# A change to a kernel

A Trainium2 kernel in raw Bass for eight cores. Each change is traced through the code before it is run; then its result is given, and at the end why.

## The inputs

From the reference program:

~~~python
kernel_name = 'mk_prb_d1_jaxref_1024_c130fe'
def setup_inputs(seed: int = 0):
    np.random.seed(seed)
    _w = jnp.asarray
    def _L0_attn_setup():
        import jax, jax.numpy as jnp
        import numpy as np
        import math
        DIM = 1024
        THETA = 10000.0
        def rope_cos_sin(seq_len, dim, dtype=jnp.float32):
            inv = 1.0 / THETA ** (jnp.arange(0, dim, 2, dtype=jnp.float32) / dim)
            t = jnp.arange(seq_len, dtype=jnp.float32)
            ang = jnp.outer(t, inv)
            return (jnp.cos(ang).astype(dtype), jnp.sin(ang).astype(dtype))
        def apply_rotary(x, cos, sin):
            B, S, D = x.shape
            xr = x[..., 0::2]
            xi = x[..., 1::2]
            or_ = xr * cos - xi * sin
            oi_ = xr * sin + xi * cos
            return jnp.stack([or_, oi_], axis=-1).reshape(B, S, D)
        key = jax.random.key(seed)
        ks = jax.random.split(key, 5)
        B, S, D = (4, 2048, DIM)
        x = jax.random.normal(ks[0], (B, S, D), dtype=jnp.float32)
        s = 1.0 / math.sqrt(D)
        wq = jax.random.normal(ks[1], (D, D), dtype=jnp.float32) * s
        wk = jax.random.normal(ks[2], (D, D), dtype=jnp.float32) * s
        wv = jax.random.normal(ks[3], (D, D), dtype=jnp.float32) * s
        wo = jax.random.normal(ks[4], (D, D), dtype=jnp.float32) * s
        return {'x': x, 'wq': wq, 'wk': wk, 'wv': wv, 'wo': wo}
    _L0_attn_in = _L0_attn_setup()
    def _L0_ffn_setup():
        import jax, jax.numpy as jnp
        import numpy as np
        HIDDEN = 1024
        N_ROUTED = 16
        N_SHARED = 2
        TOP_K = 2
        MID_R = HIDDEN // 4
        MID_S = HIDDEN // 2
        key = jax.random.key(seed)
        ks = jax.random.split(key, 8)
        s = 0.02
        return {'x': jax.random.normal(ks[0], (2, 1024, HIDDEN), dtype=jnp.float32), 'router_w': jax.random.normal(ks[1], (HIDDEN, N_ROUTED), dtype=jnp.float32) * s, 'wg_r': jax.random.normal(ks[2], (N_ROUTED, HIDDEN, MID_R), dtype=jnp.float32) * s, 'wu_r': jax.random.normal(ks[3], (N_ROUTED, HIDDEN, MID_R), dtype=jnp.float32) * s, 'wd_r': jax.random.normal(ks[4], (N_ROUTED, MID_R, HIDDEN), dtype=jnp.float32) * s, 'wg_s': jax.random.normal(ks[5], (N_SHARED, HIDDEN, MID_S), dtype=jnp.float32) * s, 'wu_s': jax.random.normal(ks[6], (N_SHARED, HIDDEN, MID_S), dtype=jnp.float32) * s, 'wd_s': jax.random.normal(ks[7], (N_SHARED, MID_S, HIDDEN), dtype=jnp.float32) * s}
    _L0_ffn_in = _L0_ffn_setup()
    _d = {
        "L0_attn_x": _L0_attn_in["x"],
        "L0_attn_wq": _L0_attn_in["wq"],
        "L0_attn_wk": _L0_attn_in["wk"],
        "L0_attn_wv": _L0_attn_in["wv"],
        "L0_attn_wo": _L0_attn_in["wo"],
        "L0_ffn_router_w": _L0_ffn_in["router_w"],
        "L0_ffn_wg_r": _L0_ffn_in["wg_r"],
        "L0_ffn_wu_r": _L0_ffn_in["wu_r"],
        "L0_ffn_wd_r": _L0_ffn_in["wd_r"],
        "L0_ffn_wg_s": _L0_ffn_in["wg_s"],
        "L0_ffn_wu_s": _L0_ffn_in["wu_s"],
        "L0_ffn_wd_s": _L0_ffn_in["wd_s"],
    }
    _x0 = _d["L0_attn_x"]
    _d["L0_attn_x"] = jax.random.normal(jax.random.fold_in(jax.random.key(seed), 1), (8, 4096, 1024), dtype=_x0.dtype)
    del _x0
    return _d
~~~

## The kernel

This version passes the check below. Parts that the changes do not touch are left out, as marked.

~~~python
import math
from contextlib import ExitStack
import numpy as np
import ml_dtypes
import concourse.bass as bass
import concourse.mybir as mybir
from concourse.bass_utils import run_bass_kernel_spmd
F32 = mybir.dt.float32
BF16 = mybir.dt.bfloat16
I32 = mybir.dt.int32
AF = mybir.ActivationFunctionType
ALU = mybir.AluOpType
AX = mybir.AxisListType
BFNP = ml_dtypes.bfloat16
S = 4096
D = 1024
NCH = 8
NE = 16
MID_R = 256
NTT = S // 512
NTOK = S // 128
NRT = 2 * S // 128 + NE - 1
SCALE = 1.0 / 32.0
EPS_LN = 1e-5
EPS_RT = 1e-9
C_ZERO, C_NHALF, C_DESC, C_ROW, C_K, C_T, C_TOK, C_P = 0, 1, 2, 18, 34, 66, 145, 177
NCST = 178
XV, REG, KEEP, END = 16512, 90240, 223360, 229344
class Chain:
    def __init__(self, eng, sem):
        self.eng, self.sem, self.n = eng, sem, 0
    def step(self, inst):
        inst.then_inc(self.sem, 1)
        self.n += 1
    def hold(self):
        self.eng.wait_ge(self.sem, self.n)
def first_plan():
    p = [("N", 0), ("N", 1), ("T", 0), ("N", 2), ("T", 1), ("N", 3), ("T", 2), ("N", 4), ("T", 3),
# ... lines 39 to 65 left out
def build():
    nc = bass.Bass("TRN2", target_bir_lowering=False)
    root = ExitStack()
    def din(name, shape, dt):
        return nc.dram_tensor(name, shape, dt, kind="ExternalInput").ap()
    def dscr(name, shape, dt):
        return nc.dram_tensor(name, shape, dt).ap()
# ... lines 73 to 87 left out
    out_d = nc.dram_tensor("out", [S + 128, D], F32, kind="ExternalOutput").ap()
# ... lines 89 to 91 left out
    def sem(stack, name):
        return stack.enter_context(nc.semaphore(name))
    def sems(stack, name, n):
        return [sem(stack, "%s%d" % (name, i)) for i in range(n)]
    slab = root.enter_context(nc.sbuf_tensor("slab", [128, END - XV], mybir.dt.uint8))
    class Area:
        def __init__(self, at, end):
            self.at, self.end = at, end
        def take(self, name, cols, dt):
            size = -(-cols * (2 if dt == BF16 else 4) // 32) * 32
            t = nc.alloc_sbuf_tensor_at(name, [128, cols], dt, offset=self.at)
            self.at += size
            assert self.at <= self.end, (name, self.at, self.end)
            return t
    keep = Area(KEEP, END)
    sqr = keep.take("squaresS", 3 * 128, BF16)
    ident, ltri, ones = sqr[:, 0:128], sqr[:, 128:256], sqr[:, 256:384]
# ... lines 109 to 116 left out
    small = keep.take("smallS", 64, F32)
    nc.const_aps.register(F32, 0.0, cst[:, C_ZERO:C_ZERO + 1])
    xv = nc.alloc_sbuf_tensor_at("xvS", [128, 9 * 4096], BF16, offset=XV)
    pall = root.enter_context(nc.psum_tensor("pall", [128, 4096], F32))
    def bank(b):
        return pall[:, b * 512:(b + 1) * 512]
    def bank16(b):
        return bank(b).bitcast(BF16)
    def xnt(tt, c):
        o = (tt + 1) * 4096 + c * 512
        return xv[:, o:o + 512]
    def run_block(tensor, vector, scalar, sync, gpsimd):
        with nc.Block() as block:
            block.tensor(tensor)
            block.vector(vector)
            block.scalar(scalar)
            block.sync(sync)
            block.gpsimd(gpsimd)
    wa_at, wb_at, wvo_at = REG + 65536, REG + 81920, REG + 98304
    stage_at, base_at = REG + 114688, REG + 126976
    def sb_at(name, cols, dt, at):
        return nc.alloc_sbuf_tensor_at(name, [128, cols], dt, offset=at)
# ... lines 139 to 141 left out
    def phase_s():
# ... lines 143 to 156 left out
        def xb(g):
            return g if g < 8 else 8 + g % 3
        def xrb(g):
            return g if g < 8 else 8 + g % 2
# ... lines 161 to 273 left out
        def scalar(act):
            act.wait_ge(s_c, 32)
            act.activation(small[:, 60:61], cst[:, C_ZERO:C_ZERO + 1], AF.Tanh)
            for p in plan:
# ... lines 278 to 286 left out
                elif p[0] == "T":
# ... lines 288 to 291 left out
                    act.copy(xv[:, o:o + 4096].rearrange("p (c t) -> p c t", c=NCH)[
                        :, :, (g % 4) * 128:(g % 4) * 128 + 128],
                        bank16(b).rearrange("p (c t) -> p c t", c=NCH)).then_inc(s_tev, 1)
                elif p[0] == "GU":
                    q = gu_no[p[1:]]
# ... lines 297 to 301 left out
                elif p[0] == "DN":
                    for h in range(2):
                        d = 8 * p[1] + 2 * p[2] + h
                        act.wait_ge(s_dn, d + 1)
                        if d >= 3:
                            act.wait_ge(s_st[d % 3], 16 * (d // 3))
                        act.copy(dst[d % 3][:, :], bank(6 + h)).then_inc(s_dne, 1)
                elif p[0] == "RT" and p[1] == 3:
                    act.wait_ge(s_lm, 1)
                    act.activation(t1[:, :], t1[:, :], AF.Exp)
                    act.activation(v32[3][:, :], v32[3][:, :], AF.Exp).then_inc(s_ex, 1)
        def vector(dve):
            own = Chain(dve, s_own)
            def do(inst):
                own.step(inst)
                own.hold()
            def over_t(v):
                return v.rearrange("p (t o) -> p t o", o=1).to_broadcast([128, NTOK, NE])
            def over_e(v):
                return v.rearrange("p (o e) -> p o e", o=1).to_broadcast([128, NTOK, NE])
            def te(a):
                return a[:, :].rearrange("p (t e) -> p t e", e=NE)
            desc = cst[:, C_DESC:C_DESC + NE]
            tok1 = cst[:, C_TOK:C_TOK + NTOK]
            def best(src, one, m):
                do(dve.reduce_max(m, te(src), AX.X))
                do(dve.tensor_tensor(te(t1), te(src), over_t(m), ALU.is_ge))
                do(dve.tensor_tensor(te(t1), te(t1), over_e(desc), ALU.mult))
                do(dve.reduce_max(v32[2][:, :], te(t1), AX.X))
                do(dve.tensor_tensor(te(one), te(t1), over_t(v32[2][:, :]), ALU.is_equal))
            def route(k):
                own.hold()
                if k == 0:
                    dve.wait_ge(s_norm, NTOK)
                    dve.wait_ge(s_tp, NTOK)
                    dve.wait_ge(s_xst[8], 16 * 12)
                    dve.wait_ge(s_xst[9], 16 * 12)
# ... lines 339 to 402 left out
                else:
                    tb = tabl[:, :].rearrange("p (t c) -> p t c", c=2)
                    do(dve.memset(tabl[:, :], 0))
                    dve.tensor_copy(tb[:, :, 0], cst[:, C_ROW:C_ROW + 1].to_broadcast([128, NRT])
                                    ).then_inc(s_pads, 1)
            sb_et = rs.take("s_et", NRT, F32)
            same = rs.take("s_same", NRT, F32)
            for p in plan:
                if p[0] == "N":
                    g = p[1]
                    s, xx = stat[g % 3], xs[xb(g)]
                    dve.wait_ge(s_x[xb(g)], 16 * (1 if g < 8 else (g - 8) // 3 + 1))
                    if g >= 3:
                        dve.wait_ge(s_norm, g - 2)
                    own.hold()
                    own.step(dve.bn_stats(s[:, 0:6], xx[:, 0:512]))
                    own.step(dve.bn_stats(s[:, 6:12], xx[:, 512:1024]))
                    own.hold()
                    own.step(dve.bn_aggr(s[:, 12:14], s[:, 0:12].rearrange("p (a b) -> p a b", a=2)))
                    own.hold()
                    own.step(dve.tensor_scalar(s[:, 14:15], s[:, 13:14], EPS_LN, None, ALU.add))
                    dve.tensor_scalar(s[:, 15:16], s[:, 12:13], -1.0, None, ALU.mult).then_inc(s_stat, 1)
                elif p[0] == "R":
                    g, n = p[1], b1_no[p]
                    dve.wait_ge(s_b1, n + 1)
                    dve.tensor_copy(lg[:, g * NE:g * NE + NE], bank(1)[:, 0:NE]).then_inc(s_b1e, 1)
                elif p[0] == "F":
                    k, n = p[1], b1_no[p]
                    dve.wait_ge(s_b1, n + 1)
                    dve.tensor_copy(wvo[:, (k // 2) * D + (k % 2) * 512:(k // 2) * D + (k % 2) * 512 + 512],
                                    bank(1)).then_inc(s_b1e, 1)
                elif p[0] == "GU":
                    tt, m = p[1:]
                    q = gu_no[p[1:]]
                    b = 2 + 2 * (q % 2)
                    dve.wait_ge(s_th, q + 1)
                    own.step(dve.scalar_tensor_tensor(th[q % 2][:, :], th[q % 2][:, :], 1.0, bank(b),
                                                      ALU.add, ALU.mult))
                    if tt >= 2 and m == 0:
                        dve.wait_ge(s_dn, 8 * (tt - 1))
                    dve.wait_ge(s_u, q + 1)
                    own.hold()
                    dve.scalar_tensor_tensor(hs[tt % 2][:, m * 512:m * 512 + 512], th[q % 2][:, :], 0.5,
                                             bank(b + 1), ALU.mult, ALU.mult).then_inc(s_h, 1)
                elif p[0] == "RT":
                    if p[1] == 0:
                        dve.wait_ge(s_b1e, NB1)
                    route(p[1])
        def gpsimd(gp):
            pn = 0
            def shared(m):
                gp.dma_start(wg[:, m * 1024:(m + 1) * 1024], wgs_d[m]).then_inc(s_w[m], 16)
                gp.dma_start(wu[:, m * 1024:(m + 1) * 1024], wus_d[m]).then_inc(s_w[m], 16)
            shared(0)
            gp.dma_start(rw[:, :], rw_d).then_inc(s_c2, 16)
            for p in plan:
                if p[0] == "N":
# ... lines 460 to 467 left out
                    gp.wait_ge(s_pown, pn)
                    gp.tensor_tensor(s[:, 17:18], s[:, 15:16], s[:, 16:17], ALU.mult).then_inc(s_pow, 1)
                    if g in (1, 3, 5):
                        shared((g + 1) // 2)
                elif p[0] == "GU":
                    tt, m = p[1:]
                    q = gu_no[p[1:]]
                    if tt == 0 and m + 4 < NCH:
                        if q:
                            gp.wait_ge(s_g, q)
                        shared(m + 4)
                    elif tt == 1 and m < 4:
                        gp.wait_ge(s_g, q)
                        for k in range(2 * m, 2 * m + 2):
                            gp.dma_start(wd[:, k * 1024:(k + 1) * 1024], wds_d[k]).then_inc(s_wd, 16)
                    elif tt in (2, 3):
                        gp.wait_ge(s_g, q)
                        if q == gu_no[2, 0]:
                            gp.wait_ge(s_tp, 8)
                            for i in range(8):
                                gp.wait_ge(s_xst[i], 16)
                        to, of, done = (wv, wv_d, s_wv) if tt == 2 else (wo, wo_d, s_wo)
                        gp.dma_start(to[:, m * D:(m + 1) * D], of[:, m * D:(m + 1) * D]).then_inc(done, 16)
                    elif tt in (6, 7):
                        gp.wait_ge(s_g, q)
                        if q == gu_no[6, 0]:
                            gp.wait_ge(s_b1, b1_no["F", 15] + 1)
                        to, of = (wk, wk_d) if tt == 6 else (wq, wq_d)
                        gp.dma_start(to[:, m * D:(m + 1) * D], of[:, m * D:(m + 1) * D]).then_inc(s_kq, 16)
            gp.dma_start(xn_d[S:S + 128, :], zero_d).then_inc(s_zero, 16)
# ... lines 498 to 503 left out
        def sync(sp):
            def load(g):
                sp.dma_start(xs[xb(g)][:, :], x_d[g * 128:g * 128 + 128, :]).then_inc(s_x[xb(g)], 16)
# ... lines 507 to 511 left out
            for p in plan:
                if p[0] == "N":
                    g = p[1]
                    sp.wait_ge(s_norm, g + 1)
                    if 8 <= g + 3 < NTOK:
                        load(g + 3)
                    sp.dma_start(xn_d[g * 128:g * 128 + 128, :], xr[xrb(g)][:, :]
                                 ).then_inc(s_xst[xrb(g)], 16)
                elif p[0] == "DN":
                    tt, j = p[1:]
                    for h in range(2):
# ... lines 523 to 534 left out
        st.close()
    kall = sb_at("kallS", NTT * 4096, BF16, REG)
    q_first = sb_at("q_first", NCH * 128, BF16, lg_at)
    s_q = sems(root, "ql", 2)
    def phase_pa():
        tab = [sb_at("p_tab%d" % i, 1536, F32, stage_at + 6144 * i) for i in range(2)]
        rot = sb_at("p_rot", 1024, F32, base_at)
        qst = sb_at("p_qst", 1024, BF16, base_at + 4096)
        s_tab, s_qst = sems(root, "p_tab", 2), sem(root, "p_qst")
        s_pair, s_rope, s_v, s_ve = sem(root, "p_pair"), sem(root, "p_rope"), sem(root, "p_v"), sem(root, "p_ve")
        s_own, s_slot, s_back = sem(root, "p_own"), sem(root, "p_slot"), sem(root, "p_back")
        NI = NTT * 4
        pairs = ((0, 1), (2, 3), (6, 7))
        def values(pe, i):
            tt, c = i // 4, i % 4
            for h in range(2):
                v = 2 * i + h
                if v >= 2:
                    pe.wait_ge(s_ve, v - 1)
                for d in range(NCH):
                    mm = pe.matmul(bank(4 + h), xnt(tt, d)[:, c * 128:c * 128 + 128],
                                   wvo[:, d * D + h * 512:d * D + h * 512 + 512],
                                   start=(d == 0), stop=(d == NCH - 1))
                mm.then_inc(s_v, 1)
        def tensor_p(pe):
            for i in range(NI):
                tt, c = i // 4, i % 4
                for kind, w in enumerate((wk, wq)):
# ... lines 563 to 571 left out
                if i >= 1:
                    values(pe, i - 1)
            values(pe, NI - 1)
        def scalar_p(act):
            for i in range(NI):
                for h in range(2):
                    act.wait_ge(s_v, 2 * i + h + 1)
                    act.copy(xv[:, i * 1024 + h * 512:i * 1024 + h * 512 + 512], bank(4 + h)
                             ).then_inc(s_ve, 1)
        def vector_p(dve):
            own = Chain(dve, s_own)
            for i in range(NI):
                tt, c = i // 4, i % 4
                tb = tab[i % 2]
                dve.wait_ge(s_tab[i % 2], 16 * (i // 2 + 1))
                for kind in range(2):
                    u = 2 * i + kind
                    b = pairs[u % 3][0] * 512
                    if kind == 0:
                        o = tt * 4096 + c * 512
                        re, im = kall[:, o:o + 512], kall[:, o + 2048:o + 2560]
                    else:
                        re, im = qst[:, 0:512], qst[:, 512:1024]
                        if i >= 1:
                            dve.wait_ge(s_qst, 32 * i)
                    dve.wait_ge(s_pair, u + 1)
                    if u >= 1:
                        dve.wait_ge(s_rope, u)
                    own.step(dve.tensor_mul(rot[:, :], pall[:, b:b + 1024], tb[:, 0:1024]))
                    own.hold()
                    own.step(dve.tensor_sub(re, rot[:, 0:512], rot[:, 512:1024]))
                    own.hold()
                    own.step(dve.tensor_mul(rot[:, :], pall[:, b:b + 1024], tb[:, 512:1536]))
                    own.hold()
                    dve.tensor_add(im, rot[:, 0:512], rot[:, 512:1024]).then_inc(s_rope, 1)
        def gpsimd_p(gp):
            for n in range(64):
                gp.wait_ge(s_pair, 3 * n // 4 + 1)
                gp.indirect_dma_start(slot_d, bass.IndirectOffsetOnAxis(ap=sidx[:, n:n + 1], axis=0),
                                      rec[:, 2 * n:2 * n + 2], None).then_inc(s_slot, 16)
            gp.wait_ge(s_slot, 16 * 64)
            gp.dma_start(tabl[:, :], slot_d.rearrange("(p t) c -> p (t c)", t=NRT)).then_inc(s_back, 16)
            gp.wait_ge(s_back, 16)
        def sync_p(sp):
            def table(i):
                sp.dma_start(tab[i % 2][:, :], tab_d[i]).then_inc(s_tab[i % 2], 16)
            table(0)
            table(1)
            for i in range(NI):
                tt, c = i // 4, i % 4
                sp.wait_ge(s_rope, 2 * i + 2)
                if i + 2 < NI:
                    table(i + 2)
                for half in range(2):
                    col = (c + 4 * half) * 128
                    sp.dma_start(q_d[4 * tt:4 * tt + 4, :, col:col + 128].rearrange("t p q -> p t q"),
                                 qst[:, half * 512:half * 512 + 512].rearrange("p (t q) -> p t q", t=4)
                                 ).then_inc(s_qst, 16)
                if i == 3:
                    sp.wait_ge(s_qst, 32 * 4)
                    sp.dma_start(q_first[:, :], q_d[0]).then_inc(s_q[0], 16)
        ar = Area(REG + 65536, KEEP)
        sc = ar.take("a_sc", S, F32)
        pr = ar.take("a_pr", S, BF16)
        qb = [q_first, ar.take("a_q1", NCH * 128, BF16)]
        ob = ar.take("a_o", D, F32)
        wgu = [ar.take("a_wgu%d" % i, 2 * NCH * MID_R, BF16) for i in range(2)]
        wdb = [ar.take("a_wd%d" % i, 2 * D, BF16) for i in range(2)]
        xg = [ar.take("a_xg%d" % i, D, BF16) for i in range(2)]
        xgt = ar.take("a_xgt", D, BF16)
        ta = ar.take("a_t", MID_R, F32)
        hh = ar.take("a_h", MID_R, BF16)
        ht = ar.take("a_ht", MID_R, BF16)
        ys = Area(XV + 8 * 8192, REG)
        yb = [ys.take("a_y%d" % i, D, F32) for i in range(2)]
        pt = [ar.take("a_pt%d" % i, 512, BF16) for i in range(3)]
        mx = small[:, 0:8]
        nmx = [small[:, 8 + i:9 + i] for i in range(2)]
        lp = [small[:, 12 + 4 * i:16 + 4 * i] for i in range(2)]
        rl = [small[:, 20 + i:21 + i] for i in range(2)]
        s_x, s_acc = sem(root, "a_xl"), sem(root, "a_acc")
        s_xg, s_wg, s_wd = sems(root, "a_xgl", 2), sems(root, "a_wgl", 2), sems(root, "a_wdl", 2)
        s_qk, s_se, s_mx, s_exp = sem(root, "a_qk"), sem(root, "a_se"), sem(root, "a_mx"), sem(root, "a_exp")
        s_t, s_te, s_av, s_oe, s_rl = sem(root, "a_t_"), sem(root, "a_te"), sem(root, "a_av"), sem(root, "a_oe"), sem(root, "a_rl")
        s_r1, s_r1e, s_r2, s_th, s_h = sem(root, "a_r1"), sem(root, "a_r1e"), sem(root, "a_r2"), sem(root, "a_th"), sem(root, "a_h_")
        s_r3, s_r3e, s_y, s_ye = sem(root, "a_r3"), sem(root, "a_r3e"), sem(root, "a_y_"), sem(root, "a_ye")
        s_own2 = sem(root, "a_own")
        B0 = 6
        NSTEP = 8 * NTOK + 9
        def stage(n):
            return ((n - B0) // 3, (n - B0) % 3) if n >= B0 else (-1, 0)
        def tensor_a(pe):
            def weigh(k):
                if k == 0:
                    pe.wait_ge(s_ve, 2 * NI)
                pe.wait_ge(s_te, k + 1)
                if k % 8 == 0 and k >= 8:
                    pe.wait_ge(s_oe, k // 8)
                for kc in range(4):
                    for h in range(2):
                        o = (4 * (k % 8) + kc) * 1024 + h * 512
                        mm = pe.matmul(bank(4 + h), pt[k % 3][:, kc * 128:kc * 128 + 128],
                                       xv[:, o:o + 512],
                                       start=(k % 8 == 0 and kc == 0), stop=(k % 8 == 7 and kc == 3))
                mm.then_inc(s_av, 1)
            def turn(k):
                pe.wait_ge(s_exp, 4 * (k // 8) + (k % 8) // 2 + 1)
                if k >= 2:
                    pe.wait_ge(s_te, k - 1)
                for kc in range(4):
                    o = (k % 8) * 512 + kc * 128
                    mm = pe.matmul(bank16(2 + k % 2)[:, kc * 128:kc * 128 + 128], pr[:, o:o + 128],
                                   ident, start=True, stop=True, is_transpose=True)
                mm.then_inc(s_t, 1)
            for n in range(NSTEP):
                i, s = n // 8, n % 8
                if i < NTOK:
                    if s == 0:
                        pe.wait_ge(s_q[i % 2], 16 * (i // 2 + 1))
                    if n == 0:
                        pe.wait_ge(s_rope, 2 * NI)
                    if n >= 2:
                        pe.wait_ge(s_se, n - 1)
                    for c in range(NCH):
                        o = s * 4096 + c * 512
                        mm = pe.matmul(bank(n % 2), qb[i % 2][:, c * 128:c * 128 + 128],
                                       kall[:, o:o + 512], start=(c == 0), stop=(c == NCH - 1))
                    mm.then_inc(s_qk, 1)
                if n >= 9 and n < 8 * NTOK:
                    weigh(n - 9)
                if 8 <= n < 8 * NTOK + 8:
                    turn(n - 8)
                if n >= 8 * NTOK:
                    weigh(n - 9)
                t, what = stage(n)
                if what == 0 and 0 <= t <= NRT:
                    if t >= 1:
                        pe.wait_ge(s_r3e, t)
                        pe.wait_ge(s_wd[(t - 1) % 2], 16 * ((t - 1) // 2 + 1))
                        for m in range(2):
                            mm = pe.matmul(bank(7), ht[:, m * 128:m * 128 + 128],
                                           wdb[(t - 1) % 2][:, m * D:m * D + 512],
                                           start=(m == 0), stop=(m == 1))
                        mm.then_inc(s_y, 1)
                    if t < NRT:
                        pe.wait_ge(s_xg[t % 2], 16 * (t // 2 + 1))
                        for c in range(NCH):
                            mm = pe.matmul(bank16(6)[:, c * 128:c * 128 + 128],
                                           xg[t % 2][:, c * 128:c * 128 + 128], ident,
                                           start=True, stop=True, is_transpose=True)
                        mm.then_inc(s_r1, 1)
                elif what == 1 and 0 <= t <= NRT:
                    if t < NRT:
                        pe.wait_ge(s_wg[t % 2], 16 * (t // 2 + 1))
                        pe.wait_ge(s_r1e, t + 1)
                        if t >= 1:
                            pe.wait_ge(s_ye, 2 * t - 1)
                        for c in range(NCH):
                            mm = pe.matmul(bank(7), xgt[:, c * 128:c * 128 + 128],
                                           wgu[t % 2][:, c * 512:(c + 1) * 512],
                                           start=(c == 0), stop=(c == NCH - 1))
                        mm.then_inc(s_r2, 1)
                    if t >= 1:
                        if t < NRT:
                            pe.wait_ge(s_r1e, t + 1)
                        for m in range(2):
                            mm = pe.matmul(bank(6), ht[:, m * 128:m * 128 + 128],
                                           wdb[(t - 1) % 2][:, m * D + 512:m * D + 1024],
                                           start=(m == 0), stop=(m == 1))
                        mm.then_inc(s_y, 1)
                elif what == 2 and 0 <= t < NRT:
                    pe.wait_ge(s_h, t + 1)
                    if t >= 1:
                        pe.wait_ge(s_ye, 2 * t)
                    for m in range(2):
                        mm = pe.matmul(bank16(6)[:, m * 128:m * 128 + 128], hh[:, m * 128:m * 128 + 128],
                                       ident, start=True, stop=True, is_transpose=True)
                    mm.then_inc(s_r3, 1)
        def scalar_a(act):
            def expo(i, k):
                if k == 0:
                    act.wait_ge(s_mx, i + 1)
                    if i >= 2:
                        act.wait_ge(s_rl, i - 1)
                if i >= 1:
                    act.wait_ge(s_t, 8 * (i - 1) + 2 * k + 2)
                act.activation(pr[:, k * 1024:(k + 1) * 1024], sc[:, k * 1024:(k + 1) * 1024], AF.Exp,
                               bias=nmx[i % 2], accum_out=lp[i % 2][:, k:k + 1]).then_inc(s_exp, 1)
            for n in range(NSTEP):
                i, s = n // 8, n % 8
                t, what = stage(n)
                if s == 0 and 1 <= i <= NTOK:
                    expo(i - 1, 2)
                if s == 1 and 1 <= i <= NTOK:
                    expo(i - 1, 3)
                if what == 0 and 0 <= t <= NRT:
                    if t >= 1:
                        act.wait_ge(s_y, 2 * t - 1)
                        if t >= 3:
                            act.wait_ge(s_acc, 16 * y_done(t - 3))
                        act.copy(yb[(t - 1) % 2][:, 0:512], bank(7)).then_inc(s_ye, 1)
                    if t < NRT:
                        act.wait_ge(s_r1, t + 1)
                        if t >= 1:
                            act.wait_ge(s_r2, t)
                        act.copy(xgt[:, :], bank16(6)).then_inc(s_r1e, 1)
                elif what == 1 and 0 <= t <= NRT:
                    if t < NRT:
                        act.wait_ge(s_r2, t + 1)
                        if t >= 1:
                            act.wait_ge(s_h, t)
                        act.activation(ta[:, :], bank(7)[:, 0:MID_R], AF.Tanh, scale=0.5).then_inc(s_th, 1)
                    if t >= 1:
                        act.wait_ge(s_y, 2 * t)
                        act.copy(yb[(t - 1) % 2][:, 512:1024], bank(6)).then_inc(s_ye, 1)
                if s == 7 and i < NTOK:
                    expo(i, 0)
                    expo(i, 1)
        def vector_a(dve):
            own = Chain(dve, s_own2)
            w_of = tabl[:, :].rearrange("p (t c) -> p t c", c=2)
            for n in range(NSTEP):
                i, s = n // 8, n % 8
                t, what = stage(n)
                if i < NTOK:
                    dve.wait_ge(s_qk, n + 1)
                    if i >= 1:
                        dve.wait_ge(s_exp, 4 * (i - 1) + s // 2 + 1)
                    dve.tensor_scalar(sc[:, s * 512:(s + 1) * 512], bank(n % 2), SCALE, None,
                                      ALU.mult, ALU.max, accum_out=mx[:, s:s + 1]).then_inc(s_se, 1)
                    if s == 7:
                        dve.wait_ge(s_se, n + 1)
                        if i >= 2:
                            dve.wait_ge(s_exp, 4 * (i - 1))
                        dve.reduce_max(nmx[i % 2], mx, AX.X, negate=True).then_inc(s_mx, 1)
                if s == 4 and 1 <= i <= NTOK:
                    dve.wait_ge(s_exp, 4 * i)
                    if i >= 3:
                        dve.wait_ge(s_oe, i - 2)
                    own.step(dve.reduce_sum(rl[(i - 1) % 2], lp[(i - 1) % 2], AX.X))
                    own.hold()
                    dve.reciprocal(rl[(i - 1) % 2], rl[(i - 1) % 2]).then_inc(s_rl, 1)
                if s == 0 and i >= 2:
                    a = i - 2
                    dve.wait_ge(s_av, 8 * a + 8)
                    dve.wait_ge(s_x, 16 * (a + 1))
                    dve.wait_ge(s_rl, a + 1)
                    dve.scalar_tensor_tensor(ob[:, :], pall[:, 4 * 512:6 * 512], rl[a % 2], ob[:, :],
                                             ALU.mult, ALU.add).then_inc(s_oe, 1)
                k = n - 8
                if 0 <= k < 8 * NTOK:
                    dve.wait_ge(s_t, k + 1)
                    if k >= 3:
                        dve.wait_ge(s_av, k - 2)
                    if k == 2:
                        dve.wait_ge(s_qst, 32 * NI)
                    dve.tensor_copy(pt[k % 3][:, :], bank16(2 + k % 2)[:, 0:512]).then_inc(s_te, 1)
                if what == 1 and 0 <= t < NRT:
                    dve.wait_ge(s_th, t + 1)
                    own.step(dve.scalar_tensor_tensor(ta[:, :], ta[:, :], 1.0, bank(7)[:, 0:MID_R],
                                                      ALU.add, ALU.mult))
                    if t >= 1:
                        dve.wait_ge(s_r3, t)
                    own.hold()
                    dve.scalar_tensor_tensor(hh[:, :], ta[:, :], w_of[:, t, 1:2].bitcast(F32),
                                             bank(7)[:, MID_R:2 * MID_R], ALU.mult, ALU.mult
                                             ).then_inc(s_h, 1)
                elif what == 2 and 0 <= t < NRT:
                    dve.wait_ge(s_r3, t + 1)
                    if t >= 1:
                        dve.wait_ge(s_y, 2 * t)
                    dve.tensor_copy(ht[:, :], bank16(6)[:, 0:MID_R]).then_inc(s_r3e, 1)
        added = []
        for n in range(NSTEP):
            t, what = stage(n)
            if n % 8 == 0 and n >= 16:
                added.append(("O", n // 8 - 2))
            if what == 1 and 1 <= t <= NRT:
                added.append(("Y", t - 1))
        def y_done(t):
            return added.index(("Y", t)) + 1
        def o_done(i):
            return added.index(("O", i)) + 1
        def gpsimd_a(gp):
            row_of = tabl[:, :].rearrange("p (t c) -> p t c", c=2)
            def rows(t):
                gp.indirect_dma_start(xg[t % 2][:, :], None, xn_d,
                                      bass.IndirectOffsetOnAxis(ap=row_of[:, t, 0:1], axis=0)
                                      ).then_inc(s_xg[t % 2], 16)
            def gate_up(t):
                gp.indirect_dma_start(wgu[t % 2][:, :], None, wgu_d,
                                      bass.IndirectOffsetOnAxis(ap=widx[:, t:t + 1], axis=0),
                                      bounds_check=last_row, oob_is_err=False).then_inc(s_wg[t % 2], 16)
            def down(t):
                gp.indirect_dma_start(wdb[t % 2][:, :], None, wdr_d,
                                      bass.IndirectOffsetOnAxis(ap=widx[:, t:t + 1], axis=0),
                                      bounds_check=last_row, oob_is_err=False).then_inc(s_wd[t % 2], 16)
            last_row = gp.to_reg(NE * 128 - 1)
            gp.wait_ge(s_v, 2 * NI)
            gp.wait_ge(s_rope, 2 * NI)
            rows(0)
            gate_up(0)
# ... lines 874 to 876 left out
            for n in range(NSTEP):
                t, what = stage(n)
                if n % 8 == 0 and n >= 16:
                    i = n // 8 - 2
                    gp.wait_ge(s_oe, i + 1)
                    if o_done(i) > 1:
                        gp.wait_ge(s_acc, 16 * (o_done(i) - 1))
                    gp.dma_start(out_d[i * 128:i * 128 + 128, :], ob[:, :], accum_op=ALU.add
                                 ).then_inc(s_acc, 16)
                if what == 0 and 0 <= t and t + 2 < NRT:
                    gp.wait_ge(s_r1, t + 1)
                    rows(t + 2)
                if what == 1 and 0 <= t <= NRT:
                    if t + 2 < NRT:
                        gp.wait_ge(s_r2, t + 1)
                        gate_up(t + 2)
                    if t >= 1:
# ... lines 894 to 896 left out
                        gp.indirect_dma_start(
                            out_d, bass.IndirectOffsetOnAxis(ap=row_of[:, t - 1, 0:1], axis=0),
                            yb[(t - 1) % 2][:, :], None, compute_op=ALU.add).then_inc(s_acc, 16)
                    if t + 1 < NRT:
                        if t >= 1:
# ... lines 902 to 904 left out
        def sync_a(sp):
            sp.wait_ge(s_pair, 2 * NI)
            sp.wait_ge(s_qst, 32 * NI)
            sp.dma_start(qb[1][:, :], q_d[1]).then_inc(s_q[1], 16)
            sp.dma_start(ob[:, :], x_d[0:128, :]).then_inc(s_x, 16)
            for i in range(NTOK):
                if i + 2 < NTOK:
                    sp.wait_ge(s_qk, 8 * (i + 1))
                    sp.dma_start(qb[i % 2][:, :], q_d[i + 2]).then_inc(s_q[i % 2], 16)
                if i >= 1:
                    sp.wait_ge(s_acc, 16 * o_done(i - 1))
                    sp.dma_start(ob[:, :], x_d[i * 128:i * 128 + 128, :]).then_inc(s_x, 16)
        def tensor(pe):
            tensor_p(pe)
            tensor_a(pe)
        def vector(dve):
            vector_p(dve)
            vector_a(dve)
        def scalar(act):
            scalar_p(act)
            scalar_a(act)
        def sync(sp):
            sync_p(sp)
            sync_a(sp)
        def gpsimd(gp):
            gpsimd_p(gp)
            gpsimd_a(gp)
        run_block(tensor, vector, scalar, sync, gpsimd)
    phase_s()
    phase_pa()
    root.close()
    return nc
def chunk_major(w):
    C = w.shape[0] // 128
    return np.ascontiguousarray(
        w.reshape(C, 128, w.shape[1]).transpose(1, 0, 2).reshape(128, -1))
# ... lines 941 to 946 left out
    def pieces(w):
        a = w.reshape(2, NCH, 128, 4, 128).transpose(0, 3, 2, 1, 4)
        return np.ascontiguousarray(a.reshape(NCH, 128, NCH * 128))
# ... lines 950 to 962 left out
def host_constants():
    squares = np.concatenate([np.eye(128), np.triu(np.ones((128, 128)), 1), np.ones((128, 128))], axis=1)
    inv = 1.0 / (10000.0 ** (np.arange(0, D, 2, dtype=np.float32) / D))
    ang = np.outer(np.arange(S, dtype=np.float32), inv)
# ... lines 967 to 974 left out
    cst[:, C_T:C_T + NRT] = np.arange(NRT)
    cst[:, C_TOK:C_TOK + NTOK] = np.arange(NTOK) * 128 + np.arange(128)[:, None] + 1
    cst[:, C_P] = np.arange(128)
    return {"cst": cst, "zeros": np.zeros((128, D), np.float32), "squares": squares.astype(BFNP), "tab": np.ascontiguousarray(tab)}
_NC_CACHE = {}
def get_nc():
    if "nc" not in _NC_CACHE:
        _NC_CACHE["nc"] = build()
    return _NC_CACHE["nc"]
# ... lines 984 to 1002 left out
~~~

## The check

Each version is built for the chip and then run in the instruction-level simulator with its race detector on. The run must end, and the outputs must be finite and agree with the reference within bounds. A version can fail by a data race, a semaphore race, a deadlock, NaN or inf, wrong values, a read of memory that it has not written, or a refusal by the build. The simulator fills memory that was never written with NaN and refuses most reads of bytes that still belong to an earlier tile.

## Change 1, to the kernel above

~~~diff
--- before.py
+++ after.py
@@ -644,15 +644,20 @@
         ht = ar.take("a_ht", MID_R, BF16)
         ys = Area(XV + 8 * 8192, REG)
         yb = [ys.take("a_y%d" % i, D, F32) for i in range(2)]
-        pt = [ar.take("a_pt%d" % i, 512, BF16) for i in range(3)]
-        mx = small[:, 0:8]
-        nmx = [small[:, 8 + i:9 + i] for i in range(2)]
-        lp = [small[:, 12 + 4 * i:16 + 4 * i] for i in range(2)]
-        rl = [small[:, 20 + i:21 + i] for i in range(2)]
+        run = ar.take("a_run", 512, F32)
+        top = ar.take("a_top", 128, F32)
+        la = [ar.take("a_l%d" % i, 128, F32) for i in range(2)]
+        ident32 = ar.take("a_ident", 128, F32)
+        one32 = small[:, 0:1]
+        mx = [small[:, 2 + i:3 + i] for i in range(2)]
+        rl = [small[:, 4 + i:5 + i] for i in range(2)]
+        turned, peak, total = bank(3)[:, 0:128], bank(3)[:, 128:256], bank(3)[:, 256:257]
         s_x, s_acc = sem(root, "a_xl"), sem(root, "a_acc")
         s_xg, s_wg, s_wd = sems(root, "a_xgl", 2), sems(root, "a_wgl", 2), sems(root, "a_wdl", 2)
-        s_qk, s_se, s_mx, s_exp = sem(root, "a_qk"), sem(root, "a_se"), sem(root, "a_mx"), sem(root, "a_exp")
-        s_t, s_te, s_av, s_oe, s_rl = sem(root, "a_t_"), sem(root, "a_te"), sem(root, "a_av"), sem(root, "a_oe"), sem(root, "a_rl")
+        s_qk, s_se, s_run, s_exp = sem(root, "a_qk"), sem(root, "a_se"), sem(root, "a_run"), sem(root, "a_exp")
+        s_top, s_tt, s_mx, s_pk, s_sub = sem(root, "a_top"), sem(root, "a_tt"), sem(root, "a_mx"), sem(root, "a_pk"), sem(root, "a_sub")
+        s_av, s_oe, s_la, s_l, s_rl = sem(root, "a_av"), sem(root, "a_oe"), sem(root, "a_la"), sem(root, "a_l"), sem(root, "a_rl")
+        s_id = sem(root, "a_id")
         s_r1, s_r1e, s_r2, s_th, s_h = sem(root, "a_r1"), sem(root, "a_r1e"), sem(root, "a_r2"), sem(root, "a_th"), sem(root, "a_h_")
         s_r3, s_r3e, s_y, s_ye = sem(root, "a_r3"), sem(root, "a_r3e"), sem(root, "a_y_"), sem(root, "a_ye")
         s_own2 = sem(root, "a_own")
@@ -664,25 +669,22 @@
             def weigh(k):
                 if k == 0:
                     pe.wait_ge(s_ve, 2 * NI)
-                pe.wait_ge(s_te, k + 1)
+                pe.wait_ge(s_exp, 4 * (k // 8) + (k % 8) // 2 + 1)
                 if k % 8 == 0 and k >= 8:
                     pe.wait_ge(s_oe, k // 8)
                 for kc in range(4):
                     for h in range(2):
                         o = (4 * (k % 8) + kc) * 1024 + h * 512
-                        mm = pe.matmul(bank(4 + h), pt[k % 3][:, kc * 128:kc * 128 + 128],
+                        mm = pe.matmul(bank(4 + h), pr[:, (k % 8) * 512 + kc * 128:(k % 8) * 512 + kc * 128 + 128],
                                        xv[:, o:o + 512],
                                        start=(k % 8 == 0 and kc == 0), stop=(k % 8 == 7 and kc == 3))
                 mm.then_inc(s_av, 1)
-            def turn(k):
-                pe.wait_ge(s_exp, 4 * (k // 8) + (k % 8) // 2 + 1)
-                if k >= 2:
-                    pe.wait_ge(s_te, k - 1)
-                for kc in range(4):
-                    o = (k % 8) * 512 + kc * 128
-                    mm = pe.matmul(bank16(2 + k % 2)[:, kc * 128:kc * 128 + 128], pr[:, o:o + 128],
-                                   ident, start=True, stop=True, is_transpose=True)
-                mm.then_inc(s_t, 1)
+            def spread(i):
+                pe.wait_ge(s_mx, i + 1)
+                if i >= 1:
+                    pe.wait_ge(s_sub, 4 * i)
+                pe.matmul(peak, mx[i % 2].to_broadcast([128, 128]), ident32[:, :],
+                          start=True, stop=True).then_inc(s_pk, 1)
             for n in range(NSTEP):
                 i, s = n // 8, n % 8
                 if i < NTOK:
@@ -690,19 +692,35 @@
                         pe.wait_ge(s_q[i % 2], 16 * (i // 2 + 1))
                     if n == 0:
                         pe.wait_ge(s_rope, 2 * NI)
-                    if n >= 2:
-                        pe.wait_ge(s_se, n - 1)
-                    for c in range(NCH):
-                        o = s * 4096 + c * 512
-                        mm = pe.matmul(bank(n % 2), qb[i % 2][:, c * 128:c * 128 + 128],
-                                       kall[:, o:o + 512], start=(c == 0), stop=(c == NCH - 1))
+                    if n >= 3:
+                        pe.wait_ge(s_se, n - 2)
+                        pe.wait_ge(s_run, n - 2)
+                    for kc in range(4):
+                        for c in range(NCH):
+                            o = s * 4096 + c * 512 + kc * 128
+                            mm = pe.matmul(bank(n % 3)[:, kc * 128:kc * 128 + 128], kall[:, o:o + 128],
+                                           qb[i % 2][:, c * 128:c * 128 + 128],
+                                           start=(c == 0), stop=(c == NCH - 1))
                     mm.then_inc(s_qk, 1)
-                if n >= 9 and n < 8 * NTOK:
+                if s == 0 and 1 <= i <= NTOK:
+                    spread(i - 1)
+                if n >= 9:
                     weigh(n - 9)
-                if 8 <= n < 8 * NTOK + 8:
-                    turn(n - 8)
-                if n >= 8 * NTOK:
-                    weigh(n - 9)
+                if s == 7 and i < NTOK:
+                    pe.wait_ge(s_top, i + 1)
+                    if i >= 1:
+                        pe.wait_ge(s_mx, i)
+                    else:
+                        pe.wait_ge(s_id, 2)
+                    pe.matmul(turned, top[:, :], ident32[:, :], start=True, stop=True, is_transpose=True
+                              ).then_inc(s_tt, 1)
+                if s == 7 and 1 <= i <= NTOK:
+                    pe.wait_ge(s_la, 2 * i)
+                    if i >= 2:
+                        pe.wait_ge(s_rl, i - 1)
+                    for h in range(2):
+                        mm = pe.matmul(total, la[h][:, :], one32, start=(h == 0), stop=(h == 1))
+                    mm.then_inc(s_l, 1)
                 t, what = stage(n)
                 if what == 0 and 0 <= t <= NRT:
                     if t >= 1:
@@ -749,16 +767,21 @@
                     mm.then_inc(s_r3, 1)
         def scalar_a(act):
             def expo(i, k):
-                if k == 0:
-                    act.wait_ge(s_mx, i + 1)
-                    if i >= 2:
-                        act.wait_ge(s_rl, i - 1)
+                act.wait_ge(s_sub, 4 * i + k + 1)
                 if i >= 1:
-                    act.wait_ge(s_t, 8 * (i - 1) + 2 * k + 2)
+                    act.wait_ge(s_av, 8 * (i - 1) + 2 * k + 2)
+                    act.wait_ge(s_la, 2 * (i - 1) + k // 2 + 1)
                 act.activation(pr[:, k * 1024:(k + 1) * 1024], sc[:, k * 1024:(k + 1) * 1024], AF.Exp,
-                               bias=nmx[i % 2], accum_out=lp[i % 2][:, k:k + 1]).then_inc(s_exp, 1)
+                               scale=SCALE).then_inc(s_exp, 1)
             for n in range(NSTEP):
                 i, s = n // 8, n % 8
+                if s == 0 and 1 <= i <= NTOK:
+                    expo(i - 1, 0)
+                if i < NTOK:
+                    act.wait_ge(s_qk, n + 1)
+                    act.copy(sc[:, s * 512:(s + 1) * 512], bank(n % 3)).then_inc(s_se, 1)
+                if s in (1, 3, 5) and 1 <= i <= NTOK:
+                    expo(i - 1, (s + 1) // 2)
                 t, what = stage(n)
                 if s == 0 and 1 <= i <= NTOK:
                     expo(i - 1, 2)
@@ -784,48 +807,65 @@
                     if t >= 1:
                         act.wait_ge(s_y, 2 * t)
                         act.copy(yb[(t - 1) % 2][:, 512:1024], bank(6)).then_inc(s_ye, 1)
-                if s == 7 and i < NTOK:
-                    expo(i, 0)
-                    expo(i, 1)
         def vector_a(dve):
             own = Chain(dve, s_own2)
             w_of = tabl[:, :].rearrange("p (t c) -> p t c", c=2)
+            def less(i, k):
+                part = sc[:, k * 1024:(k + 1) * 1024].rearrange("p (k q) -> p k q", q=128)
+                if k == 0:
+                    dve.wait_ge(s_pk, i + 1)
+                dve.wait_ge(s_se, 8 * i + 8)
+                dve.tensor_sub(part, part, peak.rearrange("p (o q) -> p o q", o=1).to_broadcast([128, 8, 128])
+                               ).then_inc(s_sub, 1)
+            def add_up(i, h):
+                dve.wait_ge(s_exp, 4 * i + 2 * h + 2)
+                if i >= 1:
+                    dve.wait_ge(s_l, i)
+                dve.reduce_sum(la[h][:, :], pr[:, h * 2048:(h + 1) * 2048].rearrange("p (k q) -> p q k", q=128),
+                               AX.X).then_inc(s_la, 1)
+            dve.wait_ge(s_qst, 32 * NI)
+            dve.tensor_copy(ident32[:, :], ident).then_inc(s_id, 1)
+            dve.tensor_copy(one32, ones[:, 0:1]).then_inc(s_id, 1)
             for n in range(NSTEP):
                 i, s = n // 8, n % 8
                 t, what = stage(n)
+                if s == 0 and 1 <= i <= NTOK:
+                    less(i - 1, 0)
                 if i < NTOK:
                     dve.wait_ge(s_qk, n + 1)
-                    if i >= 1:
-                        dve.wait_ge(s_exp, 4 * (i - 1) + s // 2 + 1)
-                    dve.tensor_scalar(sc[:, s * 512:(s + 1) * 512], bank(n % 2), SCALE, None,
-                                      ALU.mult, ALU.max, accum_out=mx[:, s:s + 1]).then_inc(s_se, 1)
+                    if n >= 1:
+                        dve.wait_ge(s_run, n)
+                    if s == 0:
+                        if i >= 1:
+                            dve.wait_ge(s_top, i)
+                        dve.tensor_copy(run[:, :], bank(n % 3)).then_inc(s_run, 1)
+                    else:
+                        dve.tensor_max(run[:, :], run[:, :], bank(n % 3)).then_inc(s_run, 1)
                     if s == 7:
-                        dve.wait_ge(s_se, n + 1)
+                        dve.wait_ge(s_run, n + 1)
+                        if i >= 1:
+                            dve.wait_ge(s_tt, i)
+                        dve.reduce_max(top[:, :], run[:, :].rearrange("p (k q) -> p q k", q=128), AX.X
+                                       ).then_inc(s_top, 1)
+                        dve.wait_ge(s_tt, i + 1)
                         if i >= 2:
-                            dve.wait_ge(s_exp, 4 * (i - 1))
-                        dve.reduce_max(nmx[i % 2], mx, AX.X, negate=True).then_inc(s_mx, 1)
-                if s == 4 and 1 <= i <= NTOK:
-                    dve.wait_ge(s_exp, 4 * i)
-                    if i >= 3:
-                        dve.wait_ge(s_oe, i - 2)
-                    own.step(dve.reduce_sum(rl[(i - 1) % 2], lp[(i - 1) % 2], AX.X))
-                    own.hold()
-                    dve.reciprocal(rl[(i - 1) % 2], rl[(i - 1) % 2]).then_inc(s_rl, 1)
+                            dve.wait_ge(s_pk, i - 1)
+                        dve.reduce_max(mx[i % 2], turned, AX.X).then_inc(s_mx, 1)
+                if s in (1, 3, 5) and 1 <= i <= NTOK:
+                    less(i - 1, (s + 1) // 2)
+                if s in (2, 6) and 1 <= i <= NTOK:
+                    add_up(i - 1, s // 4)
                 if s == 0 and i >= 2:
                     a = i - 2
+                    dve.wait_ge(s_l, a + 1)
+                    if a >= 2:
+                        dve.wait_ge(s_oe, a - 1)
+                    dve.reciprocal(rl[a % 2], total).then_inc(s_rl, 1)
                     dve.wait_ge(s_av, 8 * a + 8)
                     dve.wait_ge(s_x, 16 * (a + 1))
                     dve.wait_ge(s_rl, a + 1)
                     dve.scalar_tensor_tensor(ob[:, :], pall[:, 4 * 512:6 * 512], rl[a % 2], ob[:, :],
                                              ALU.mult, ALU.add).then_inc(s_oe, 1)
-                k = n - 8
-                if 0 <= k < 8 * NTOK:
-                    dve.wait_ge(s_t, k + 1)
-                    if k >= 3:
-                        dve.wait_ge(s_av, k - 2)
-                    if k == 2:
-                        dve.wait_ge(s_qst, 32 * NI)
-                    dve.tensor_copy(pt[k % 3][:, :], bank16(2 + k % 2)[:, 0:512]).then_inc(s_te, 1)
                 if what == 1 and 0 <= t < NRT:
                     dve.wait_ge(s_th, t + 1)
                     own.step(dve.scalar_tensor_tensor(ta[:, :], ta[:, :], 1.0, bank(7)[:, 0:MID_R],
~~~

### Trace

1. The diff, hunk by hunk.
 - Allocation: `pt` (3 x 1024 B), `nmx`, `lp` and the 8-column `mx` go. `run`, `top`, `la[2]` and `ident32` arrive in `ar`; `one32`, `mx[2]` and `rl[2]` are in `small`; `turned`, `peak` and `total` are in bank 3. New semaphores: `s_run, s_top, s_tt, s_pk, s_sub, s_la, s_l, s_id`; `s_t` and `s_te` are gone.
 - `tensor_a`: `weigh` reads `pr` directly and waits on `s_exp`; `turn` becomes `spread`; scores are produced transposed into `bank(n % 3)`; a `turned` transpose and a `total` sum are added at s == 7.
 - `scalar_a`: `expo` waits on `s_sub`, `s_av`, `s_la`; there is a new `act.copy` into `sc`, a new `expo(i-1, 0)` at s == 0, and `expo(i-1, (s+1)//2)` at s = 1, 3, 5. The `expo(i, 0)`, `expo(i, 1)` at s == 7 are removed.
 - `vector_a`: `less`, `add_up`, running max, column max and the reciprocal from `total`; the `pt` evacuation is removed.

2. Space, in bytes. `ar` runs from REG+65536 to KEEP = REG+133120, which is 67584. sc 16384, pr 8192, q1 2048, ob 4096, wgu 16384, wdb 8192, xg 4096, xgt 2048, ta 1024, hh 512, ht 512 give 63488. Then run 2048, top 512, la 1024, ident32 512 give 67584. `assert self.at <= self.end` holds with equality.

3. Overlays. `run` is at REG+129024..131072, in the tail of `rot`; `top`, `la` and `ident32` lie on `qst` (REG+131072..133120). Could a store of `qst` still be reading? `dve.wait_ge(s_qst, 32 * NI)` stands before the first write of `ident32`, and all later Vector writes follow it. `s_qst` at its full total also means that `s_rope` has reached 2*NI, so the last `rot` read is over. The address `lg_at` of `q_first` is on a line left out.

4. New operands. The fp32 transpose writes fp32 to PSUM. `peak` uses a step-0 fp32 stationary operand; as arithmetic it gives `mx` broadcast over partitions. `total` is 128 x 1, accumulated over h = 0, 1 with adjacent matmuls. `ident32` and `one32` are written under `s_id`, and `pe.wait_ge(s_id, 2)` precedes the first transpose; `spread(0)` follows it on the same queue. The four `kc` groups of a score bank finish one after another, so a later start clears only bits of finished groups. The Trainium skill's PSUM page says that such a start clears bits over the bank and leaves data alone.

5. Bank 0 at n = 0: `act.copy(sc..., bank(n % 3))` and `dve.tensor_copy(run[:, :], bank(n % 3))` both wait only on `s_qk >= 1`. Nothing orders these two reads of one bank. The Trainium skill's PSUM page counts ScalarE read against VectorE read on one bank and quadrant as a collision on the chip. Whether the detector flags two reads is not shown by any printed line; this stays a possible B.

6. Trips n = 0..7. PE needs `s_se` and `s_run` at n-2 from n = 3; both engines follow each score bank. At n = 7 the Vector engine gives `s_top` = 1, PE the transpose `s_tt` = 1, Vector `s_mx` = 1. Stage (0, 0) is at n = 6 and stage (0, 1) at n = 7; `s_r1e` = 1, `s_th` = 1, `s_h` = 1 are reached in turn. ACT has copied eight pieces, so `s_se` = 8. No wait is left open here.

7. Which `expo` calls does ACT issue at n = 8? The new lines give `expo(0, 0)`, then the copy. Below them the hunk prints as unchanged context:
 `if s == 0 and 1 <= i <= NTOK:` / `expo(i - 1, 2)`.
 The next lines of the kernel, `if s == 1 ...: expo(i - 1, 3)`, lie between hunks. The headers `-749,16 +767,21` and `-784,48 +807,65` have offset +23 at the end of the first and +23 at the start of the second, so nothing between them was altered. Both old calls are still there beside the new ones. Each row block therefore issues six exponentials, in the order 0, 2, 1, 3, 2, 3.

8. ACT at n = 8 by hand. `expo(0, 0)` waits `s_sub >= 1`. PE reaches `spread(0)` at n = 8 after the score matmul, with `s_mx` = 1, giving `s_pk` = 1. Vector runs `less(0, 0)` with `s_se >= 8`, giving `s_sub` = 1. The exponential completes, `s_exp` = 1. The copy after `s_qk >= 9` gives `s_se` = 9. Then the retained `expo(0, 2)` waits `act.wait_ge(s_sub, 4 * 0 + 2 + 1)`, that is 3.

9. Can Vector bring `s_sub` to 3 on its own? `less(0, 1)` is at n = 9 and `less(0, 2)` at n = 11. At n = 9 it needs `s_qk >= 10`. PE at n = 8 passes `s_h >= 1` and does the `r3` transpose; at n = 9 it issues scores with `s_se >= 7`, `s_run >= 7`. Vector does the maximum and `less(0, 1)`: `s_sub` = 2.
 At n = 10, s = 2, Vector reaches `add_up(0, 0)`, whose first wait is `dve.wait_ge(s_exp, 2)`. `s_exp` is 1: the next exponential in ACT's queue is the one held on `s_sub >= 3`. Vector stops at n = 10, two trips before `less(0, 2)`.

10. Could another producer release either wait? `s_sub` is incremented only in `less`, on Vector; `s_exp` only in `expo`, on ACT. ACT cannot go round its own wait because its stream is in order, and neither can Vector. The cycle is ACT waiting for `less(0, 2)`, which is behind `add_up(0, 0)`, which waits for ACT's second exponential.
 PE closes a second cycle: at n = 10, stage (1, 1), `pe.wait_ge(s_r1e, 2)` needs the ACT copy at n = 9, which is behind the same blocked `expo(0, 2)`. Without that copy PE never issues the scores of n = 11, whose `s_qk` = 12 Vector would need before `less(0, 2)`.

11. Without the leftover calls, would the new order run? ACT at n = 9 would do `expo(0, 1)` after `less(0, 1)`, giving `s_exp` = 2, and `add_up(0, 0)` at n = 10 would go on. The intended schedule is consistent at that point, so it is the retained pair that breaks it.

12. Remaining places. Bank 3 reuse: `turned` for i waits `s_top >= i+1`, which Vector gives after `less(i-1, 3)` at s = 5 in its queue; `spread(i)` waits `s_sub >= 4*i`. `total` is read by the reciprocal under `s_l`, and its columns are disjoint from `peak` and `turned`. `small` columns 0..5 are rewritten after the first phase has ended. A later middle trip and the last trip are never reached.

13. Weighing. The ACT and Vector cycle at n = 8 to 10 follows from printed lines on every schedule. The shared read of score banks by ACT and Vector is earlier in time, yet its detection is uncertain. The forecast is a hang in the first block, with a PSUM bank conflict as the alternative.

Verdict before the run: it deadlocks (chance of passing: 3 in 100).

### Result

The version failed with a data race.

~~~text
PsumBankConflict: PSUM bank conflict (core 0): DVE READ(pall) and the earlier Activation READ(pall) both use PSUM bank 0, partitions 0-31, and nothing orders them: the earlier instruction is Activation instruction #260 and engine DVE is only synchronized with Activation instructions through #257.
Prior Instruction I-23203 : ACT TensorCopy out=[dt.float32@a_sc_4598_set:[[4096, 128], [1, 512]]] in=[dt.float32@pall_set:[[4096, 128], [1, 512]]]  update:S[a_se]++1
Current Instruction I-20756 : DVE TensorCopy out=[dt.float32@a_run_4614_set:[[512, 128], [1, 512]]] in=[dt.float32@pall_set:[[4096, 128], [1, 512]]]  update:S[a_run]++1
~~~

## Trying a fix

Step 5 found this: Activation #260 copies bank 0 into `sc` while DVE's first `run` copy reads it, DVE being synchronized only through #257. Ordering is needed there, and between the `turned` read and `total` write in bank 3. Steps 7 to 10 give the leftover exponentials' deadlock.

~~~diff
--- before.py
+++ after.py
@@ -717,4 +717,5 @@
                 if s == 7 and 1 <= i <= NTOK:
                     pe.wait_ge(s_la, 2 * i)
+                    pe.wait_ge(s_mx, min(i + 1, NTOK))
                     if i >= 2:
                         pe.wait_ge(s_rl, i - 1)
@@ -780,12 +781,10 @@
                 if i < NTOK:
                     act.wait_ge(s_qk, n + 1)
+                    if i >= 1:
+                        act.wait_ge(s_exp, 4 * (i - 1) + s // 2 + 1)
                     act.copy(sc[:, s * 512:(s + 1) * 512], bank(n % 3)).then_inc(s_se, 1)
                 if s in (1, 3, 5) and 1 <= i <= NTOK:
                     expo(i - 1, (s + 1) // 2)
                 t, what = stage(n)
-                if s == 0 and 1 <= i <= NTOK:
-                    expo(i - 1, 2)
-                if s == 1 and 1 <= i <= NTOK:
-                    expo(i - 1, 3)
                 if what == 0 and 0 <= t <= NRT:
                     if t >= 1:
@@ -834,4 +833,5 @@
                 if i < NTOK:
                     dve.wait_ge(s_qk, n + 1)
+                    dve.wait_ge(s_se, n + 1)
                     if n >= 1:
                         dve.wait_ge(s_run, n)
~~~

`s_se` at n + 1 puts each DVE score read after ACT's, and `s_mx` puts `total` after the read of `turned`, capped at NTOK for the last block. Four exponentials per block remain, and `s_exp` guards the rewriting of `sc`. Each new wait has its producer earlier in the streams, so no cycle is expected. The risks left are the step-0 fp32 stationary operand, the fp32 transpose and same-engine hazards, which no run has reached yet. Chance of passing: 77 in 100.

The patched version passed the check.

The pass confirms that, with the patch applied, no bank conflict or hang remains in the simulator. The patch cures the fault by real order and gives up the overlap of ACT's and Vector's reads of one score bank. The added `s_mx` and `s_exp` waits were not tested alone, so the run does not prove either necessary. The patched version was not run on a chip.

## Why change 1 failed

Two engines on one PSUM bank and quadrant conflict even when both only read, and a shared wait on the producer does not order them. The rule comes from the message, and the Trainium skill's PSUM page agrees. Before the change only Vector's `tensor_scalar` read the score banks in this phase, and PE's wait on `s_se` guarded their reuse.

The second fault is a hang: an in-order queue must not wait for a count whose producer stands, on another queue, behind a wait for its own later work.

On a chip the run would go wrong if the reads overlap: that page measured `PSUM_COLLISION` and mostly wrong data for ScalarE reads against VectorE reads.

The trace in hindsight. Step 5 found the exact pair, then left it as "a possible B" because no printed line showed whether two reads are flagged. Step 13 ranked the later hang above it. Yet the check runs with a race detector on and counts a data race as a failure, and the skill page that step 5 itself cites includes reads against reads. The conflict comes at n = 0, before the hang at n = 8 to 10 can form.

The hang of steps 7 to 10 follows from the code but was not run. The patched version deletes `expo(i - 1, 2)` at s == 0 and `expo(i - 1, 3)` at s == 1, so it does not have it.

Step 9 miscounts: Vector stops at n = 10, one trip before `less(0, 2)` at n = 11, not two.

Step 12 takes disjoint columns of bank 3 as a defence, but the conflict goes by bank and quadrant. At s == 7 for 1 <= i < NTOK, no printed wait of the failing version orders PE's `total` matmul after Vector's `reduce_max` of `turned`, which reads the same bank. The failing run stopped before that trip, and the patched version orders the pair with `s_mx`.

To carry over. When a change gives a second engine its own read of a PSUM bank, look for a wait between the two readers; a shared wait on the producer does not order them, and two reads still conflict where they share a quadrant of the bank.
